# A change to a kernel

A Trainium2 kernel in raw Bass. Each change is traced through the code before it is run; then its result is given, and at the end why.

## The inputs

From the reference program:

~~~python
kernel_name = 'mk_conv_preact_d4_conv_nhwc768_r4_536b5c'
~~~

The reference program's inputs, by name, type and shape:

~~~text
x: float32 [1, 16, 16, 192]
L0_conv_qkv_w: float32 [192, 576]
L0_conv_qkv_b: float32 [576]
L0_conv_proj_w: float32 [192, 192]
L0_conv_proj_b: float32 [192]
L0_conv_rel_pos_h: float32 [31, 16]
L0_conv_rel_pos_w: float32 [31, 16]
L1_conv_wq: float32 [192, 192]
L1_conv_bq: float32 [192]
L1_conv_wk: float32 [192, 192]
L1_conv_bk: float32 [192]
L1_conv_wv: float32 [192, 192]
L1_conv_bv: float32 [192]
L1_conv_wo: float32 [192, 192]
L1_conv_bo: float32 [192]
L1_conv_attn_biases: float32 [12, 2]
L1_conv_ln1_g: float32 [192]
L1_conv_ln1_b: float32 [192]
L1_conv_ln3_g: float32 [192]
L1_conv_ln3_b: float32 [192]
L1_conv_w1: float32 [192, 768]
L1_conv_b1: float32 [768]
L1_conv_w2: float32 [768, 192]
L1_conv_b2: float32 [192]
L2_conv_registers: float32 [16, 192]
L2_conv_qkv_w: float32 [576, 192]
L2_conv_qkv_b: float32 [576]
L2_conv_out_w: float32 [192, 192]
L2_conv_out_b: float32 [192]
L3_conv_qkv_w: float32 [576, 192]
L3_conv_qkv_b: float32 [576]
L3_conv_proj_w: float32 [192, 192]
L3_conv_proj_b: float32 [192]
L3_conv_rel_pos_h: float32 [63, 16]
L3_conv_rel_pos_w: float32 [63, 16]
~~~

## The kernel

This version passes the check below. Parts that the changes do not touch are left out, as marked.

~~~python
from contextlib import ExitStack
import numpy as np
import concourse.bass as bass
from concourse import mybir
from concourse.alu_op_type import AluOpType as ALU
ACT = mybir.ActivationFunctionType
AX = mybir.AxisListType
F32 = mybir.dt.float32
F32R = mybir.dt.float32r
BF16 = mybir.dt.bfloat16
SIDE = 16
T = SIDE * SIDE
C = 192
CC = 96
NC = C // CC
HD = 16
NH = C // HD
HPC = CC // HD
P = 128
NG = 3
GH = 4
NPR = 6
DMA_WARM = (2, 3, 3, 2)
TURNS = ((0,), (1,), (2, 3), (4, 5), (6, 7), (8, 9, 10, 11))
COPIES = ((0,), (1,), (2, 3), (4, 5), (6, 7), (8, 9), (10, 11))
TURN_OF = {h: t for t, heads in enumerate(TURNS) for h in heads}
COPY_OF = {h: c for c, heads in enumerate(COPIES) for h in heads}
REG_SLOTS = (2, 6, 10)
REL_PARTS = ((0, 0, slice(0, NG)), (0, 1, slice(0, NG)), (1, 0, slice(0, NG)), (1, 1, slice(0, 1)), (1, 1, slice(1, NG)))
AFTER_MAXIMA = (8, 9)
COPIED_AFTER = {1: 2, 2: 3, 4: 4, 6: 5, 7: 6}
NREG = 16
FF = 768
FM = FF // P
KEY0 = NREG
REG1 = KEY0 + T
KW = REG1 + 32
REACH = (SIDE // 2 + 3) * SIDE
WINDOW = NREG + REACH
GN_GROUP = C // 32
GN_EPS = 1e-5
LN_EPS = 1e-5
NREL = 2 * SIDE - 1
QK_SCALE = HD ** -0.5
MASKED = -2.0 ** 100
LAYERS = 4
REL_LAYERS = (0, 3)
PAIRED = 64 + GH
TURNED = HD // 2 * HPC
KEYS_AT = 64
PACKED = KEYS_AT + TURNED
Q2 = NG * P
BLOCKS = 7
FREE = P - BLOCKS * HD
Q_HIGH, Q_LOW, Q_AGAIN, ROW_HIGH, COL_HIGH, ROW_LOW, COL_LOW = range(BLOCKS)
VEC = {name: 2 * n for n, name in enumerate(
    [f"bk{l}" for l in range(LAYERS)] + ["bkp"]
    + [f"{v}{l}" for l in range(LAYERS) for v in ("bq", "bo")] + ["bqp", "ln1g", "ln1b", "ln3g", "ln3b", "b2"])}
HOT_HALF = NH // 2
ZERO_HEADS = NH // 2
SCALED = ("w0", "w2", "w1", "wp", "w3")
def build(nc, a, out):
    with ExitStack() as ctx:
        def sb(name, shape, dt=F32):
            return ctx.enter_context(nc.sbuf_tensor(name, shape, dt))
        def key_column(l):
            return Q2 if l in REL_LAYERS else C
        def rows_of(stack, block, first=0, last=T):
            return stack[FREE + block:P:BLOCKS, :, first:last]
        def ps(name, shape):
            return ctx.enter_context(nc.psum_tensor(name, shape, F32))
        X = sb("X", [CC, NC, T])
        XN = sb("XN", [CC, NC, T])
        FL = sb("FL", [CC, NC, T])
        MV = sb("MV", [P, 2, 2])
        ST = sb("ST", [P, 2, 6])
        TN = sb("TN", [P, 2, C])
        EPS = sb("EPS", [P, 1])
        VE = sb("VE", [P, 2])
        Y0 = sb("Y0", [P, 2])
        YN = sb("YN", [P, 2])
        QF = sb("QF", [CC, NC, T])
        KF = sb("KF", [CC, NC, T])
        QH = sb("QH", [CC, NC, T], F32R)
        QL = sb("QL", [CC, NC, T], F32R)
        KH = sb("KH", [CC, NC, T], F32R)
        KL = sb("KL", [CC, NC, T], F32R)
        QHL = sb("QHL", [P, NG, T], F32R)
        RF = {part: sb(f"RF{part}", [TURNED, NC, T]) for part in "qk"}
        ROWH = sb("ROWH", [PAIRED, NG, T], F32R)
        ROWL = sb("ROWL", [PAIRED, NG, T], F32R)
        COLH = sb("COLH", [64, NG, T], F32R)
        COLL = sb("COLL", [64, NG, T], F32R)
        QS = [sb(f"QS{i}", [P, NH, T], F32R) for i in range(2)]
        KS = sb("KS", [P, NH, KW], F32R)
        VX = sb("VX", [P, 2, NH, 32])
        VR = sb("VR", [P, NH, 32])
        PR = sb("PR", [P, NPR, 2 * T])
        PG = [sb(f"PG{i}", [P, T]) for i in range(2)]
        NM = sb("NM", [P, len(TURNS), 2, 32], F32R)
        TURNED_U = sb("TURNED_U", [P, T // 32, 32])
        TURNED_O = sb("TURNED_O", [P, T // 32, 32])
        RD = sb("RD", [P, T // 32, 1])
        O = [sb(f"O{i}", [P, T]) for i in range(NG)]
        SUMS = sb("SUMS", [CC, NC, 2])
        SQUARED = sb("SQUARED", [CC, NC, T])
        GM = sb("GM", [CC, NC, 2])
        GT = sb("GT", [CC, 6, NC])
        WQKV = [sb(f"WQKV{l}", [CC, NC, key_column(l) + 2 * C]) for l in range(LAYERS)]
        WP = sb("WP", [CC, NC, NC * PACKED])
        WO = [sb(f"WO{l}", [P, NG, C]) for l in range(LAYERS)]
        VB = sb("VB", [P, LAYERS, C])
# ... lines 113 to 115 left out
        VECS = sb("VECS", [PACKED, 2 * len(VEC)])
        QBIAS = sb("QBIAS", [P, len(REL_LAYERS), NG])
        RELT = sb("RELT", [P, 4, GH * 32])
        RELH = sb("RELH", [P, 4, GH * 32], F32R)
        RELL = sb("RELL", [P, 4, GH * 32], F32R)
        ROPE = sb("ROPE", [PACKED, 2, T])
        GAVG = sb("GAVG", [CC, CC])
        HOT = sb("HOT", [P, T])
        PCOL = sb("PCOL", [P, 3])
        ABT = sb("ABT", [P, 2, NH])
        ABH = sb("ABH", [P, 2, NH], F32R)
        ABL = sb("ABL", [P, 2, NH])
        ABS = sb("ABS", [P, 3, NH])
        REGT = sb("REGT", [CC, NC, P])
        KRF = sb("KRF", [CC, NC, NREG])
        KRH = sb("KRH", [CC, NC, NREG], F32R)
        KRL = sb("KRL", [CC, NC, NREG], F32R)
        VRB = sb("VRB", [P, C])
        WARM = sb("WARM", [P, 512], BF16)
        IDF = sb("IDF", [P, P])
        IDR = sb("IDR", [P, P], F32R)
        RINGS = [[ps(f"RING{r}{i}", [P, 512]) for i in range(2)] for r in range(2)]
        PA = ps("PA", [P, 512])
        PB = ps("PB", [P, 512])
        PC = [ps(f"PC{i}", [P, 512]) for i in range(2)]
        def y_psum(i):
            return (PA, PB)[i][0:CC, 0:T]
        def stats_psum(i):
            return (PA, PB)[i][0:CC, 0:2]
        def tokens_psum(q):
            return PC[q][:, 0:C]
        def hidden(m):
            return PR[:, m // 2, m % 2 * T:(m % 2 + 1) * T]
        RING_OF = {"q": 1, "w": 1, "vr": 1, "r": 1, "e": 1, "f": 1}
        MAXIMA = [PB, RINGS[0][1], RINGS[0][0]]
        def ring_order(l):
            found = [("q", l, 0), ("w", l, 0)] if l in REL_LAYERS else []
            found += [("vr", 1, 0)] if l == 1 else []
            for h in range(NH):
                if l == 2 and h in REG_SLOTS:
                    found.append(("r", l, h // GH))
                if h not in AFTER_MAXIMA:
                    found.append(("e", l, h))
            if l == 1:
                found += [("f", l, m) for m in range(FM // 2)]
            return found
        def readers(kind, l, i):
            return {"e": [("probs", i + 1)], "r": [("reg probs", i + 1)],
                    "f": [("hid", 2 * i + 2)], "q": [("ql", NG)], "w": [("rel l", len(REL_PARTS))], "vr": [("vr", 1)]}[kind]
        uses = [[], []]
        for l in range(LAYERS):
            for use in ring_order(l):
                uses[RING_OF[use[0]]].append(use)
        number = {use: n for ring in uses for n, use in enumerate(ring)}
        def rel_bank(l, w, b):
            if w == 0:
                return PC[b]
            return slot("w", l, 0) if b else PA
        def rel_psum(l, w, b):
            if w == 0:
                return rel_bank(l, w, b)[0:PAIRED, 0:NG * P].rearrange("p (g r x) -> p g r x", g=NG, r=2)
            return rel_bank(l, w, b)[0:64, 0:NG * P].rearrange("p (c g r) -> p g r c", c=SIDE // 2, g=NG)
        def q_psum(l, g):
            return (PA, PC[1], slot("q", l, 0))[g][:, 0:T]
        def chunk_psum(part, l, i):
            return (PC[part == "k"] if i else PA if part == "q" else PB)[0:CC, 0:T]
        def swapped_rows(part):
            return slice(KEYS_AT, PACKED) if part == "k" else slice(0, TURNED)
        def swapped_psum(i):
            return (PC[0] if i else PA)[0:PACKED, T:2 * T]
        def by_parity(tile):
            return tile.rearrange("p (m r c) -> p r m c", m=SIDE // 2, r=2)
        def in_order(tile):
            return tile.rearrange("p (r m c) -> p m r c", r=2, m=SIDE // 2)
        def rel_part(tiles, w, b):
            if w == 0:
                return tiles[0][:, :, :].rearrange("p g (r b x) -> p b g r x", r=2, b=2)[:, b]
            return tiles[1][:, :, :].rearrange("p g (r b c) -> p b g r c", r=SIDE, b=2)[:, b]
        def reach(l, k):
            if l != 2:
                return slice(0, T)
            return slice(T - REACH, T) if k else slice(0, REACH)
        def half(tile, l, k):
            n = REACH if l == 2 else T
            return tile[:, k * n:(k + 1) * n]
        def turn_bank(t):
            return PC[1] if t in (1, 3) else PA
        def exponents(l, h):
            return RINGS[0][h % 2] if h in AFTER_MAXIMA else slot("e", l, h)
        def slot(*use):
            return RINGS[RING_OF[use[0]]][number[use] % 2]
        loads = [("x", X, "xT"), ("w0", WQKV[0], "w0"), ("hot", HOT, "hot"),
# ... lines 208 to 214 left out
        names += ["ident", "eps", "backgrounds", "warm", "keys zero", "act chain", "dve chain", "pool chain", "hot rows",
                  "one rows", "zero rows", "kr psum", "kr f", "kr parts", "kr stack", "vr psum", "vr", "ab cols",
                  "ab rows", "mask rows", "k scaled", "rel hi", "rel lo", "idr", "rows clear", "stored", "hid psum", "hid", "ff psum"]
        signals = {name: {l: count for l in range(LAYERS)} for name, count in {
            "squares": NC, "gstats": NC, "ve": NC, "gm": NC, "nv": NC, "y0": NC, "xn": 2,
            "v psum": 1, "max psum": NH, "max": NH, "v": 2, "mt psum": len(TURNS), "mt": len(COPIES),
            "scores": NH, "probs": NH, "pv": NH, "o": NG, "y psum": NC}.items()}
        signals |= {name: {l: NC for l in range(LAYERS)} for name in ("kh", "kl")}
        signals |= {"q psum": {0: NG, 1: NC, 2: NC, 3: NG}, "k psum": {l: NC for l in range(LAYERS)},
                    "turned": {1: 4 * NC}, "qf": {1: NC}, "kf": {1: NC},
                    "qh": {0: NG, 1: NC, 2: NC, 3: NG}, "ql": {0: NG, 1: NC, 2: NC, 3: NG},
                    "q stack": {0: 5 * 16, 1: 3 * 16, 2: 2 * 16, 3: 5 * 16},
                    "k stack": {l: (3 if l in REL_LAYERS else 2) * 16 for l in range(LAYERS)},
                    "later heads": {l: (1 if l in REL_LAYERS else 4) * 16 for l in range(LAYERS)}}
        signals |= {"later keys": {l: 2 * 16 for l in range(LAYERS)},
                    "first rows": {0: 4 * 16, 1: 16, 2: 2 * 16, 3: 4 * 16}}
        signals |= {"x": {l: 3 * NC if l == 1 else NC for l in range(LAYERS)}, "sums": {0: 1}}
        signals |= {name: {l: count for l in REL_LAYERS} for name, count in {
            "rel psum": 4, "rel h": len(REL_PARTS), "rel l": len(REL_PARTS), "second heads": 4 * 16, "third heads": 4 * 16,
# ... lines 234 to 239 left out
        sems = {name: ctx.enter_context(nc.semaphore(name.replace(" ", "_"))) for name in names}
        def sem(name):
            return sems[name]
        def upto(name, l, count):
            return sems[name], sum(c for k, c in signals[name].items() if k < l) + count
        def loaded(eng, *what):
            for name in what:
                eng.wait_ge(sem(f"{name} loaded"), 16)
        def vec(name, i, rows=slice(0, CC)):
            return VECS[rows, VEC[name] + i:VEC[name] + i + 1]
        block = ctx.enter_context(nc.Block())
        @block.sync
        def _(sync):
            def load(wanted):
                for name, tile, src in wanted:
                    dst = tile[:, :, :] if len(tile.shape) == 3 else tile[:, :]
                    sync.dma_start(dst, a[src]).then_inc(sem(f"{name} loaded"), 16)
            load(loads)
            for l in range(LAYERS):
                def move(signal, stack, src, done, count=None):
                    sync.wait_ge(*upto(signal, l, count or signals[signal][l]))
                    sync.dma_start(stack.bitcast(F32), src.bitcast(F32)).then_inc(sem(done), 16)
# ... lines 262 to 273 left out
                def move_group(signal, block, src, g, count):
                    move(signal, rows_of(queries, block)[:, g * GH:(g + 1) * GH], src[:, g, :],
                         ("q stack", "second heads", "third heads")[g], count)
                def high_queries(g):
                    for block in (Q_AGAIN, Q_HIGH):
                        move_group("qh", block, QHL[0:64], g, g + 1)
                def low_queries(g):
                    move_group("ql", Q_LOW, QHL[64:128], g, g + 1)
# ... lines 282 to 288 left out
                def row_terms(g):
                    for name, block, src in (("rel h", ROW_HIGH, ROWH), ("rel l", ROW_LOW, ROWL))[:2 if g else 1]:
                        for r in range(2):
                            places = slice(r * P, (r + 1) * P)
                            first = 0 if r else GH
                            move(name, rows_of(queries, block)[:, g * GH:(g + 1) * GH, places], src[first:first + 64, g, places],
                                 ("q stack", "second heads", "third heads")[g], 2)
# ... lines 296 to 306 left out
        def _(pool):
# ... lines 308 to 320 left out
            def background(n, tile, value):
                g.memset(tile, value).then_inc(sem("backgrounds"), 1)
                pool.wait_ge(sem("backgrounds"), n)
# ... lines 324 to 331 left out
            def scale_keys(name, w, first=C):
                loaded(pool, name)
                g.tensor_scalar(w[:, :, first:first + C], w[:, :, first:first + C], QK_SCALE, None, ALU.mult)\
                    .then_inc(sem("k scaled"), 1)
                pool.wait_ge(sem("k scaled"), 2 + SCALED.index(name))
# ... lines 337 to 339 left out
            def move_first_rows(l):
                if l == 2:
                    pool.wait_ge(*upto("ql", l, 1))
                    pool.dma_start(rows_of(QS[l % 2], Q_LOW)[:, 0:HPC].bitcast(F32), QL[:, 0, :].bitcast(F32))\
                        .then_inc(sem("first rows"), 16)
                pool.wait_ge(*upto("kh", l, 1))
                pool.dma_start(rows_of(KS, Q_LOW, KEY0, REG1)[:, 0:HPC].bitcast(F32), KH[:, 0, :].bitcast(F32))\
                    .then_inc(sem("first rows"), 16)
            def move_column_terms(l, g, done):
                heads = slice(g * GH, (g + 1) * GH)
                for name, block, src in (("rel h", COL_HIGH, COLH), ("rel l", COL_LOW, COLL)):
                    pool.wait_ge(*upto(name, l, 5 if g else 4))
                    pool.dma_start(rows_of(QS[l % 2], block)[:, heads].bitcast(F32), src[:, g, :].bitcast(F32))\
                        .then_inc(sem(done), 16)
            for l in range(LAYERS):
# ... lines 355 to 357 left out
                if l in REL_LAYERS:
                    for group, done in ((1, "second queries"), (2, "third queries")):
                        heads = slice(group * GH, (group + 1) * GH)
                        pool.wait_ge(*upto("qh", l, group + 1))
                        for block in (Q_AGAIN, Q_HIGH):
                            pool.dma_start(rows_of(QS[l % 2], block)[:, heads].bitcast(F32), QHL[0:64, group, :].bitcast(F32))\
                                .then_inc(sem(done), 16)
                        pool.wait_ge(*upto("ql", l, group + 1))
                        pool.dma_start(rows_of(QS[l % 2], Q_LOW)[:, heads].bitcast(F32), QHL[64:128, group, :].bitcast(F32))\
                            .then_inc(sem(done), 16)
                    pool.wait_ge(*upto("rel l", l, 2))
                    for r in range(2):
                        places = slice(r * P, (r + 1) * P)
# ... lines 371 to 377 left out
                if l == 0:
                    background(4, VR[:, :, :], 0.0)
                    loaded(pool, "abt", "pcol", "hot")
                    g.tensor_scalar(ABH[:, :, :], ABT[:, :, :], 1.0, None, ALU.mult).then_inc(sem("ab cols"), 1)
                    pool.wait_ge(sem("ab cols"), 1)
                    g.tensor_tensor(ABL[:, :, :], ABT[:, :, :], ABH[:, :, :].bitcast(F32), ALU.subtract).then_inc(sem("ab cols"), 1)
                    g.tensor_scalar(ABS[:, 0:2, :], ABH[:, :, :].bitcast(F32), PCOL[:, 0:1], None, ALU.mult).then_inc(sem("ab cols"), 1)
                    pool.wait_ge(sem("ab cols"), 3)
                    g.tensor_scalar(ABL[:, :, :], ABL[:, :, :], PCOL[:, 1:2], None, ALU.mult).then_inc(sem("ab cols"), 1)
                    pool.wait_ge(sem("ab cols"), 4)
                    g.tensor_tensor(ABS[:, 0:2, :], ABS[:, 0:2, :], ABL[:, :, :], ALU.add).then_inc(sem("ab cols"), 1)
                    pool.wait_ge(sem("ab cols"), 5)
                    g.tensor_tensor(ABS[:, 2, :], ABS[:, 0, :], ABS[:, 1, :], ALU.subtract).then_inc(sem("ab cols"), 1)
                    pool.wait_ge(sem("ab cols"), 6)
                    for h in range(NH):
                        g.tensor_scalar(QS[1][:, h, :], HOT[:, :], ABS[:, 2, h:h + 1], ABS[:, 1, h:h + 1], ALU.mult, ALU.add).then_inc(sem("ab rows"), 1)
                        pool.wait_ge(sem("ab rows"), h + 1)
                    scale_keys("w2", WQKV[2])
# ... lines 396 to 400 left out
                        if m < NC - 1:
                            ins.then_inc(sem("pool chain"), 1)
                            pool.wait_ge(sem("pool chain"), 2)
                    ins.then_inc(sem("k scaled"), 1)
                    pool.wait_ge(sem("k scaled"), 2 + SCALED.index("wp"))
                    scale_keys("w3", WQKV[3], Q2)
                if l == 1:
                    pool.wait_ge(sem("ab rows"), NH)
                    move_first_rows(1)
                    pool.wait_ge(sem("turned"), 6)
                    g.tensor_tensor(QF[0:TURNED, 1, :], QF[0:TURNED, 1, :], RF["q"][:, 1, :], ALU.add).then_inc(sem("qf"), 1)
                    pool.wait_ge(*upto("qh", 1, 2))
                    g.tensor_tensor(QL[:, 1, :], QF[:, 1, :], QH[:, 1, :].bitcast(F32), ALU.subtract).then_inc(sem("ql"), 1)
                    pool.wait_ge(*upto("scores", 0, NH))
                    pool.wait_ge(sem("kr parts"), 2)
                    for col in (0, REG1):
                        for block, src in ((Q_HIGH, KRH), (Q_LOW, KRH), (Q_AGAIN, KRL)):
                            for i in range(NC):
                                pool.dma_start(rows_of(KS, block, col, col + NREG)[:, i * HPC:(i + 1) * HPC], src[:, i, :])\
# ... lines 420 to 424 left out
        def _(act):
            n = [0]
            def link(ins):
                n[0] += 1
                ins.then_inc(sem("act chain"), 1)
                act.wait_ge(sem("act chain"), n[0])
            A = nc.scalar.activation
            def rel_parts():
                loaded(act, "relt")
                A(RELH[:, :, :], RELT[:, :, :], ACT.Copy).then_inc(sem("rel hi"), 1)
            def hot_rows():
                loaded(act, "hot")
                A(KS[:, 0:HOT_HALF, KEY0:REG1], HOT[:, None, :].to_broadcast([P, HOT_HALF, T]), ACT.Copy)\
                    .then_inc(sem("hot rows"), 1)
            def register_keys():
                act.wait_ge(sem("kr psum"), 1)
                for i in range(NC):
                    A(KRF[:, i, :], RINGS[0][1][0:CC, i * NREG:(i + 1) * NREG], ACT.Identity,
                      bias=vec("bk2", i)).then_inc(sem("kr f"), 1)
            def squares(l):
                if l == 0:
                    loaded(act, "x")
                for i in range(NC):
                    if l:
                        act.wait_ge(*upto("x", l - 1, signals["x"][l - 1] - NC + i + 1))
                    A(SQUARED[:, i, :], X[:, i, :], ACT.Square, accum_out=SUMS[:, i, 1:2]).then_inc(sem("squares"), 1)
            def rsqrt_gn(l):
                if l == 0:
                    act.wait_ge(sem("eps"), 1)
                for i in range(NC):
                    act.wait_ge(*upto("ve", l, i + 1))
                    link(A(GT[:, 1, i:i + 1], GT[:, 0, i:i + 1], ACT.Ln, scale=-1.0, bias=EPS[0:CC, :]))
                    A(GT[:, 2, i:i + 1], GT[:, 1, i:i + 1], ACT.Exp, scale=-0.5).then_inc(sem("y0"), 1)
            def layer_norm(t):
                act.wait_ge(*upto("ln stats", t, 2))
                A(Y0[:, :], MV[:, :, 1], ACT.Ln, bias=EPS[:, :]).then_inc(sem("ln ln"), 1)
                act.wait_ge(*upto("ln ln", t, 1))
                A(Y0[:, :], Y0[:, :], ACT.Exp, scale=-0.5).then_inc(sem("ln y0"), 1)
                g, b = ("ln1g", "ln1b") if t == 1 else ("ln3g", "ln3b")
                act.wait_ge(*upto("ln back", t, 1))
                A(XN[:, 0, :], y_psum(0), ACT.Identity, bias=vec(b, 0), scale=vec(g, 0)).then_inc(sem("ni"), 1)
            def k_high(l, i):
                act.wait_ge(*upto("k psum", l, i + 1))
                A(KH[:, i, :], chunk_psum("k", l, i), ACT.Identity, bias=vec(f"bk{l}", i)).then_inc(sem("kh"), 1)
            def move_keys(l, i):
                act.wait_ge(*upto("kh", l, i + 1))
                heads = slice(i * HPC, (i + 1) * HPC)
                for block in (Q_HIGH, Q_LOW) if i else (Q_HIGH,):
                    act.dma_start(rows_of(KS, block, KEY0, REG1)[:, heads].bitcast(F32), KH[:, i, :].bitcast(F32))\
                        .then_inc(sem("later keys" if i else "k stack"), 16)
            def queries_keys(l):
                if l == 1:
                    for i in range(NC):
                        act.wait_ge(*upto("qf", 1, i + 1))
                        A(QH[:, i, :], QF[:, i, :], ACT.Copy).then_inc(sem("qh"), 1)
                        act.wait_ge(*upto("kf", 1, i + 1))
                        A(KH[:, i, :], KF[:, i, :], ACT.Copy).then_inc(sem("kh"), 1)
                        move_keys(l, i)
# ... lines 483 to 505 left out
            def maxima(l, c):
                heads = COPIES[c]
                t = TURN_OF[heads[0]]
                act.wait_ge(*upto("mt psum", l, t + 1))
                A(QS[l % 2][0:GH, heads[0]:heads[-1] + 1, :], turn_bank(t)[0:GH, None, 0:T].to_broadcast([GH, len(heads), T]),
                  ACT.Copy).then_inc(sem("mt"), 1)
            def probs(l, h):
                act.wait_ge(*upto("scores", l, h + 1))
                if h >= NPR:
                    act.wait_ge(*upto("pv", l, h - NPR + 1))
                n = 2 * (REACH if l == 2 else T)
                A(PR[:, h % NPR, 0:n], exponents(l, h)[:, 0:n], ACT.Exp).then_inc(sem("probs"), 1)
            def reg_probs(l, g):
                act.wait_ge(*upto("reg psum", l, g + 1))
                if g >= 2:
                    act.wait_ge(*upto("pv", l, GH * (g - 1)))
                A(PG[g % 2][:, :], slot("r", l, g)[:, 0:T], ACT.Exp).then_inc(sem("reg probs"), 1)
# ... lines 523 to 525 left out
            for l in range(LAYERS):
# ... lines 527 to 543 left out
                if l == 1:
# ... lines 545 to 547 left out
                    for m in range(FM):
                        act.wait_ge(sem("hid psum"), m // 2 + 1)
                        A(hidden(m), slot("f", 1, m // 2)[:, m % 2 * T:(m % 2 + 1) * T], ACT.Gelu, bias=B1[:, m:m + 1])\
                            .then_inc(sem("hid"), 1)
                    act.preload_act_table_set("natural_log_exp_and_others")
            act.wait_ge(*upto("x", 3, NC))
            act.dma_start(out[:, 1, :], X[:, 1, :]).then_inc(sem("stored"), 16)
        @block.vector
        def _(dve):
            n = [0]
            def link(ins):
                n[0] += 1
                ins.then_inc(sem("dve chain"), 1)
                dve.wait_ge(sem("dve chain"), n[0])
            V = nc.vector
            def selectors():
                dve.wait_ge(sem("ident"), 1)
                V.tensor_copy(IDR[:, :], IDF[:, :]).then_inc(sem("idr"), 1)
            def rel_parts():
                dve.wait_ge(sem("rel hi"), 1)
                V.tensor_tensor(RELL[:, :, :], RELT[:, :, :], RELH[:, :, :].bitcast(F32), ALU.subtract)\
                    .then_inc(sem("rel lo"), 1)
            def group_norm(l, dst):
                if l == 0:
                    V.tensor_reduce(SUMS[:, :, 0], X[:, :, :], AX.X, ALU.add).then_inc(sem("sums"), 1)
                def row(n, i):
                    return GT[:, n, i:i + 1]
                def variance(i):
                    dve.wait_ge(*upto("gstats", l, i + 1))
                    mean, square = stats_psum(i)[:, 0:1], stats_psum(i)[:, 1:2]
                    V.tensor_scalar(row(0, i), mean, mean, square, ALU.mult, ALU.subtract).then_inc(sem("ve"), 1)
                    V.tensor_copy(GM[:, i, :], stats_psum(i)).then_inc(sem("gm"), 1)
                def half_variance(i):
                    dve.wait_ge(*upto("ve", l, i + 1))
                    V.tensor_scalar(row(3, i), row(0, i), -GN_EPS, 0.5, ALU.add, ALU.mult).then_inc(sem("nv"), 1)
                def inverse_root(i):
                    dve.wait_ge(*upto("y0", l, i + 1))
                    dve.wait_ge(*upto("nv", l, i + 1))
                    link(V.tensor_scalar(row(4, i), row(2, i), row(2, i), row(3, i), ALU.mult, ALU.mult))
                    link(V.scalar_tensor_tensor(out=row(5, i), in0=row(4, i), scalar=1.5, in1=row(2, i),
                                                op0=ALU.add, op1=ALU.mult))
                def applied(i):
                    dve.wait_ge(*upto("gm", l, i + 1))
                    V.tensor_scalar(dst[:, i, :], X[:, i, :], GM[:, i, 0:1], row(5, i),
                                    ALU.subtract, ALU.mult).then_inc(sem("xn"), 1)
                variance(0)
                half_variance(0)
# ... lines 595 to 600 left out
            def layer_norm(t):
# ... lines 602 to 607 left out
                dve.wait_ge(*upto("ln stats", t, 2))
                V.tensor_scalar(VE[:, :], MV[:, :, 1], LN_EPS, None, ALU.add).then_inc(sem("ln ve"), 1)
                dve.wait_ge(*upto("ln ve", t, 1))
                dve.wait_ge(*upto("ln y0", t, 1))
# ... lines 612 to 614 left out
                V.scalar_tensor_tensor(out=YN[:, :], in0=YN[:, :], scalar=1.5, in1=Y0[:, :],
                                       op0=ALU.add, op1=ALU.mult).then_inc(sem("ln yn"), 1)
                dve.wait_ge(*upto("ln yn", t, 1))
                for q in range(2):
                    V.tensor_scalar(TN[:, q, :], tokens_psum(q), MV[:, q, 0:1], YN[:, q:q + 1], ALU.subtract, ALU.mult)\
                        .then_inc(sem("ln normed"), 1)
                g, b = ("ln1g", "ln1b") if t == 1 else ("ln3g", "ln3b")
                dve.wait_ge(*upto("ln back", t, 2))
                V.tensor_scalar(XN[:, 1, :], y_psum(1), vec(g, 1), vec(b, 1), ALU.mult, ALU.add).then_inc(sem("nj"), 1)
            def hi_lo(src, hi, lo, src_ready, hi_signal, hi_ready, lo_signal):
                dve.wait_ge(*src_ready)
                V.tensor_copy(hi, src).then_inc(sem(hi_signal), 1)
                dve.wait_ge(*hi_ready)
                V.tensor_tensor(lo, src, hi.bitcast(F32), ALU.subtract).then_inc(sem(lo_signal), 1)
            def rotated(part, i, dst, done):
                dve.wait_ge(*upto(f"{part} psum", 1, i + 1))
                V.scalar_tensor_tensor(out=dst[:, i, :], in0=chunk_psum(part, 1, i), scalar=vec(f"b{part}1", i),
                                       in1=ROPE[0:CC, 0, :], op0=ALU.add, op1=ALU.mult).then_inc(sem("turned"), 1)
                rows = swapped_rows(part)
                V.scalar_tensor_tensor(out=RF[part][:, i, :], in0=swapped_psum(i)[rows], scalar=vec(f"b{part}p", i, rows),
                                       in1=ROPE[rows, 1, :], op0=ALU.add, op1=ALU.mult).then_inc(sem("turned"), 1)
                if part == "k" or i == 0:
                    dve.wait_ge(sem("turned"), 4 * i + (4 if part == "k" else 2))
                    V.tensor_tensor(dst[0:TURNED, i, :], dst[0:TURNED, i, :], RF[part][:, i, :], ALU.add).then_inc(sem(done), 1)
            def rotated_low(part, i, src, hi, lo):
                dve.wait_ge(*upto(f"{part}h", 1, i + 1))
                V.tensor_tensor(lo[:, i, :], src[:, i, :], hi[:, i, :].bitcast(F32), ALU.subtract)\
                    .then_inc(sem(f"{part}l"), 1)
            def queries_keys(l):
                def low_part(lo, part, hi, bias, ready, done, i):
                    dve.wait_ge(*upto(ready, l, i + 1))
                    V.scalar_tensor_tensor(out=lo[:, i, :], in0=chunk_psum(part, l, i),
                                           scalar=vec(bias, i), in1=hi[:, i, :].bitcast(F32), op0=ALU.add,
                                           op1=ALU.subtract).then_inc(sem(done), 1)
                if l == 1:
                    loaded(dve, "rope")
                    for i in range(NC):
                        rotated("q", i, QF, "qf")
                        rotated("k", i, KF, "kf")
                        if i == 0:
                            dve.wait_ge(*upto("qf", 1, 1))
                            rotated_low("q", 0, QF, QH, QL)
                        else:
                            value_columns(1)
                        rotated_low("k", i, KF, KH, KL)
                else:
                    if l == 2:
# ... lines 662 to 664 left out
                    else:
                        for g in range(NG):
                            dve.wait_ge(*upto("qh", l, g + 1))
                            V.scalar_tensor_tensor(out=QHL[64:128, g, :], in0=q_psum(l, g)[64:128],
                                                   scalar=QBIAS[64:128, REL_LAYERS.index(l), g:g + 1],
                                                   in1=QHL[64:128, g, :].bitcast(F32), op0=ALU.add, op1=ALU.subtract)\
                                .then_inc(sem("ql"), 1)
                        low_part(KL, "k", KH, f"bk{l}", "kh", "kl", 0)
                if l in REL_LAYERS:
                    for n_part, (w, b, groups) in enumerate(REL_PARTS):
                        dve.wait_ge(*upto("rel h", l, n_part + 1))
                        V.tensor_tensor(rel_part((ROWL, COLL), w, b)[:, groups], rel_psum(l, w, b)[:, groups],
                                        rel_part((ROWH, COLH), w, b)[:, groups].bitcast(F32), ALU.subtract).then_inc(sem("rel l"), 1)
                    low_part(KL, "k", KH, f"bk{l}", "kh", "kl", 1)
            def value_columns(l):
                dve.wait_ge(*upto("v psum", l, 1))
                if l == 0:
                    loaded(dve, "vb0")
                    dve.wait_ge(sem("backgrounds"), 1)
                for c in range(2):
                    V.tensor_tensor(VX[:, c, :, 0:HD], RINGS[0][0][:, c * C:(c + 1) * C].rearrange("p (h d) -> p h d", h=NH),
                                    VB[:, l, :].rearrange("p (h d) -> p h d", h=NH), ALU.add).then_inc(sem("v"), 1)
            def maximum(l, h):
                dve.wait_ge(*upto("max psum", l, h + 1))
                n_keys = WINDOW if l == 2 else T
                V.tensor_reduce(NM[:, TURN_OF[h], :, h % GH],
                                MAXIMA[h % 3][:, 0:2 * n_keys].rearrange("p (q k) -> p q k", q=2),
                                AX.X, ALU.max, negate=True).then_inc(sem("max"), 1)
            def normalised(l, g):
                dve.wait_ge(*upto("pv", l, GH * (g + 1)))
                link(V.transpose(TURNED_U[:, :, :].rearrange("p b r -> p (b r)"), PC[g % 2][:, 0:T]))
                link(V.reciprocal(RD[:, :, :], TURNED_U[:, :, HD:HD + 1]))
                link(V.tensor_tensor(TURNED_O[:, :, :], TURNED_U[:, :, :], RD[:, :, :].to_broadcast([P, T // 32, 32]),
                                     ALU.mult))
                V.transpose(O[g][:, :], TURNED_O[:, :, :].rearrange("p b r -> p (b r)")).then_inc(sem("o"), 1)
            def hot_rows():
                loaded(dve, "hot")
                V.tensor_copy(KS[:, HOT_HALF:NH, KEY0:REG1], HOT[:, None, :].to_broadcast([P, NH - HOT_HALF, T]))\
                    .then_inc(sem("hot rows"), 1)
            def registers():
                hi_lo(KRF[:, :, :], KRH[:, :, :], KRL[:, :, :], (sem("kr f"), NC), "kr parts", (sem("kr parts"), 1),
                      "kr parts")
                dve.wait_ge(sem("vr psum"), 1)
                loaded(dve, "vb")
                V.tensor_tensor(VRB[:, :], slot("vr", 1, 0)[:, 0:C], VB[:, 2, :], ALU.add).then_inc(sem("vr"), 1)
            def register_values():
                dve.wait_ge(sem("vr"), 1)
                dve.wait_ge(sem("backgrounds"), 4)
                loaded(dve, "pcol")
                for j in range(GH):
                    q = slice(32 * j, 32 * j + 32)
                    V.tensor_scalar(VR[q, j:NH:GH, 0:HD],
                                    VRB[q, :].rearrange("p (h d) -> p h d", h=NH)[:, j:NH:GH], PCOL[q, 2:3], None,
                                    ALU.mult).then_inc(sem("vr"), 1)
                    V.tensor_copy(VR[q, j:NH:GH, HD:32], PCOL[q, 2:3, None].to_broadcast([32, NG, HD]))\
                        .then_inc(sem("vr"), 1)
            V.memset(QS[0][0:FREE, ZERO_HEADS:NH, :].bitcast(F32), 0.0).then_inc(sem("zero rows"), 1)
            selectors()
# ... lines 723 to 764 left out
        def _(pe):
            M = nc.tensor.matmul
            def keep_warm(bank, n):
                for _ in range(n):
                    M(bank, WARM[:, 0:P], WARM[:, :], start=True, stop=True)
            def take(*use):
                if number[use] >= 2:
                    former = uses[RING_OF[use[0]]][number[use] - 2]
                    for name, count in readers(*former):
                        pe.wait_ge(*upto(name, former[1], count))
                return slot(*use)
            def chunk_ready(ready, k):
                pe.wait_ge(*ready[k])
            def project(dst, w, c0, ready):
                for k in range(NC):
                    chunk_ready(ready, k)
                    ins = M(dst, w[:, k, c0:c0 + CC], XN[:, k, :], start=(k == 0), stop=(k == NC - 1))
                return ins
            def relative(l, w):
                if w == 0:
                    pe.wait_ge(sem("rel lo"), 1)
                    pe.wait_ge(*upto("ql", l, NG))
                else:
                    take("w", l, 0)
                table = 2 * REL_LAYERS.index(l) + w
                if w == 0:
                    for m in range(SIDE // 2):
                        terms = rel_bank(l, w, m // 4)[0:PAIRED, 0:NG * P].rearrange("p (g r m c) -> p m g r c", g=NG, r=2, m=SIDE // 4)
                        queries = QHL[:, :, :].rearrange("p g (r m c) -> p m g r c", r=2, m=SIDE // 2)[:, m]
                        for part in (RELH, RELL):
                            lhsT = part[:, table, (SIDE - 2 - 2 * m) * GH:(NREL - 2 * m) * GH]
                            ins = M(terms[:, m % 4], lhsT, queries, start=(part is RELH), stop=(part is RELL), skip_group_check=True)
                        if m % 4 == 3:
                            ins.then_inc(sem("rel psum"), 1)
                    return
                for i in range(SIDE):
                    terms = rel_bank(l, w, i // 8)[0:64, i % 8 * NG * SIDE:(i % 8 + 1) * NG * SIDE]
                    queries = QHL[:, :, i:T:SIDE]
                    for part in (RELH, RELL):
                        lhsT = part[:, table, (SIDE - 1 - i) * GH:(NREL - i) * GH]
                        ins = M(terms.rearrange("p (g c) -> p g c", g=NG), lhsT, queries, start=(part is RELH),
                                stop=(part is RELL))
                    if i % 8 == 7:
                        ins.then_inc(sem("rel psum"), 1)
            def value_chunk(l, c):
                s = RINGS[0][0][:, c * C:(c + 1) * C]
                for k in range(NC):
                    ins = M(s, XN[:, k, c * P:(c + 1) * P], WQKV[l][:, k, key_column(l) + C:key_column(l) + 2 * C],
                            start=(k == 0), stop=(k == NC - 1))
                if c:
                    ins.then_inc(sem("v psum"), 1)
# ... lines 816 to 837 left out
            def turn_maxima(l, t):
                pe.wait_ge(*upto("max", l, TURNS[t][-1] + 1))
                if t == 0:
                    pe.wait_ge(sem("idr"), 1)
                if t == 1:
                    pe.wait_ge(*upto("kl", l, NC))
                if t >= 2:
                    former = TURNS[t - 1 if t == len(TURNS) - 1 else t - 2]
                    pe.wait_ge(*upto("mt", l, COPY_OF[former[-1]] + 1))
                for q in range(2):
                    ins = M(turn_bank(t)[0:32, q * P:(q + 1) * P], NM[:, t, q, :], IDR[:, :], start=True, stop=True)
                ins.then_inc(sem("mt psum"), 1)
            def reg_scores(l, g):
                s = take("r", l, g)
                pe.wait_ge(*upto("mt", l, COPY_OF[GH * g + GH - 1] + 1))
                for j in range(GH):
                    dst = s[32 * j:32 * j + 32, 0:T]
                    ins = M(dst, KS[:, GH * g + j, REG1:KW].bitcast(F32), QS[l % 2][:, GH * g + j, :].bitcast(F32),
                            start=True, stop=True)
                ins.then_inc(sem("reg psum"), 1)
            def scores(l, h):
                if h in AFTER_MAXIMA:
                    pe.wait_ge(*upto("max", l, NH))
                    s = exponents(l, h)
                else:
                    s = take("e", l, h)
                pe.wait_ge(*upto("mt", l, COPY_OF[h] + 1))
                for k in range(2):
                    ins = M(half(s, l, k), KS[:, h, KEY0 + k * P:KEY0 + (k + 1) * P], QS[l % 2][:, h, reach(l, k)],
                            start=True, stop=True)
                ins.then_inc(sem("scores"), 1)
# ... lines 869 to 875 left out
                        pe.wait_ge(sem("vr"), 1 + 2 * GH)
# ... lines 877 to 880 left out
                def columns(h):
                    return PC[g % 2][32 * (h % GH):32 * (h % GH) + 32, 0:T]
# ... lines 883 to 890 left out
            def out_project(l, g):
                if g == 0:
                    loaded(pe, f"wo{l}")
                pe.wait_ge(*upto("o", l, g + 1))
                for m in range(NC):
                    ins = M(y_psum(m), WO[l][:, g, m * CC:(m + 1) * CC], in_order(O[g][:, :]) if l in REL_LAYERS else O[g][:, :], start=(g == 0),
                            stop=(g == NG - 1), skip_group_check=True)
                    if g == NG - 1:
                        ins.then_inc(sem("y psum"), 1)
            def register_keys():
                s = RINGS[0][1]
                pe.wait_ge(sem("k scaled"), 2 + SCALED.index("w2"))
                for m in range(NC):
                    for k in range(NC):
                        ins = M(s[0:CC, m * NREG:(m + 1) * NREG], WQKV[2][:, k, C + m * CC:C + (m + 1) * CC],
                                REGT[:, k, 0:NREG], start=(k == 0), stop=(k == NC - 1))
                ins.then_inc(sem("kr psum"), 1)
            def register_values():
                loaded(pe, "w2", "regt")
                s = take("vr", 1, 0)
                for k in range(NC):
                    ins = M(s[:, 0:C], REGT[:, k, :], WQKV[2][:, k, 2 * C:3 * C], start=(k == 0), stop=(k == NC - 1))
                ins.then_inc(sem("vr psum"), 1)
            def layer_norm(t, free, ready, n_ready):
                for k in range(NC):
                    pe.wait_ge(ready, n_ready - NC + k + 1)
                    for q in range(2):
                        ins = M(tokens_psum(q)[:, k * CC:(k + 1) * CC], FL[:, k, q * P:(q + 1) * P], IDF[0:CC, 0:CC], start=True, stop=True)
# ... lines 919 to 929 left out
            for l in range(LAYERS):
# ... lines 931 to 955 left out
                if l in REL_LAYERS:
# ... lines 957 to 967 left out
                    pe.wait_ge(sem("k scaled"), 2 + SCALED.index(f"w{l}"))
                    project(chunk_psum("k", l, 0), WQKV[l], Q2, ready).then_inc(sem("k psum"), 1)
                else:
                    if l == 1:
                        loaded(pe, "wp")
                    pe.wait_ge(sem("k scaled"), 2 + SCALED.index("wp" if l == 1 else f"w{l}"))
                    if l == 2:
                        for k in range(NC):
                            chunk_ready(ready, k)
                            for part, c0 in (("q", 0), ("k", C)):
                                ins = M(chunk_psum(part, l, 0), WQKV[l][:, k, c0:c0 + CC], XN[:, k, :], start=(k == 0),
                                        stop=(k == NC - 1), skip_group_check=True)
                                if k == NC - 1:
                                    ins.then_inc(sem(f"{part} psum"), 1)
                    for m in range(1 if l == 2 else 0, NC):
                        for part, c0 in (("q", m * CC), ("k", C + m * CC)):
                            last = project(chunk_psum(part, l, m), WQKV[l], c0, ready)
                            if l == 1 and part == "q":
                                for k in range(NC):
                                    chunk_ready(ready, k)
                                    last = M(swapped_psum(m), WP[:, k, m * PACKED:(m + 1) * PACKED], XN[:, k, :],
                                             start=(k == 0), stop=(k == NC - 1))
                            last.then_inc(sem(f"{part} psum"), 1)
                if l in REL_LAYERS:
                    for w in range(2):
                        relative(l, w)
                        keep_warm(RINGS[0][1][:, :], 2 if w else 1)
                    pe.wait_ge(*upto("rel l", l, 2))
                    project(chunk_psum("k", l, 1), WQKV[l], Q2 + CC, ready).then_inc(sem("k psum"), 1)
                for c in range(2):
                    value_chunk(l, c)
                if l == 0:
# ... lines 1000 to 1084 left out
                        pe.wait_ge(sem("hid"), c + 1)
# ... lines 1086 to 1090 left out
def layouts(inp):
# ... lines 1092 to 1097 left out
    def qk_order(l, w):
        by_head = order_turned if l == 1 else order
        q = w[..., np.tile(order2, (1, 2)).reshape(Q2)] if l in REL_LAYERS else w[..., by_head]
        k = w[..., C + by_head]
        return np.concatenate([q, k, w[..., 2 * C:]], -1)
    def chunks(w):
        return np.ascontiguousarray(w.reshape(NC, CC, -1).transpose(1, 0, 2))
    def column(v):
        return v.reshape(NC, CC).T
    def by_quadrant(w):
        padded = np.zeros((NG, GH, 32, C), f32)
        padded[:, :, :HD] = w.reshape(NG, GH, HD, C)
        return np.ascontiguousarray(padded.transpose(1, 2, 0, 3).reshape(P, NG, C))
    def swapped(w):
        return w.reshape(*w.shape[:-1], NH, 2, HD // 2)[..., ::-1, :].reshape(w.shape)
    def toeplitz(rel):
        t = np.zeros((2, HD, GH, 32, GH), f32)
        for j in range(GH):
            t[:, :, j, :NREL, j] = rel[:NREL][::-1].T
        return t.reshape(P, GH * 32)
    L = {k: np.asarray(v) for k, v in inp.items()}
# ... lines 1119 to 1126 left out
    def packed(q, k):
        both = np.zeros((*q.shape[:-1], NC, PACKED), f32)
        for w, first in ((q, 0), (k, KEYS_AT)):
            turned = swapped(w)[..., order_turned].reshape(*w.shape[:-1], NC, CC)[..., :TURNED]
            both[..., first:first + TURNED] = turned
        return both
# ... lines 1133 to 1137 left out
    for name, rows in (("bqp", slice(0, TURNED)), ("bkp", slice(KEYS_AT, PACKED))):
# ... lines 1139 to 1186 left out
def kernel(**inputs):
    import concourse.bacc as bacc
    from concourse.bass_utils import run_bass_kernel_spmd
    nc = bacc.Bacc("TRN2", target_bir_lowering=False, num_devices=1)
    arrays = layouts(inputs)
    args = {name: nc.dram_tensor(f"in_{name}", v.shape, F32, kind="ExternalInput").ap() for name, v in arrays.items()}
    out = nc.dram_tensor("out_xT", (CC, NC, T), F32, kind="ExternalOutput").ap()
    build(nc, args, out)
    r = run_bass_kernel_spmd(nc, [{f"in_{name}": v for name, v in arrays.items()}], core_ids=[0])
    got = r.results[0]["out_xT"]
    return got.transpose(2, 1, 0).reshape(1, SIDE, SIDE, C)
~~~

## The check

Each version is built for the chip and then run in the instruction-level simulator with its race detector on. The run must end, and the outputs must be finite and agree with the reference within bounds. A version can fail by a data race, a semaphore race, a deadlock, NaN or inf, wrong values, a read of memory that it has not written, or a refusal by the build. The simulator fills memory that was never written with NaN and refuses most reads of bytes that still belong to an earlier tile.

## Change 1, to the kernel above

~~~diff
--- before.py
+++ after.py
@@ -221,7 +221,7 @@
             "scores": NH, "probs": NH, "pv": NH, "o": NG, "y psum": NC}.items()}
         signals |= {name: {l: NC for l in range(LAYERS)} for name in ("kh", "kl")}
         signals |= {"q psum": {0: NG, 1: NC, 2: NC, 3: NG}, "k psum": {l: NC for l in range(LAYERS)},
-                    "turned": {1: 4 * NC}, "qf": {1: NC}, "kf": {1: NC},
+                    "turned": {1: 4 * NC}, "swapped psum": {1: NC}, "qf": {1: NC}, "kf": {1: NC},
                     "qh": {0: NG, 1: NC, 2: NC, 3: NG}, "ql": {0: NG, 1: NC, 2: NC, 3: NG},
                     "q stack": {0: 5 * 16, 1: 3 * 16, 2: 2 * 16, 3: 5 * 16},
                     "k stack": {l: (3 if l in REL_LAYERS else 2) * 16 for l in range(LAYERS)},
@@ -407,7 +407,7 @@
                 if l == 1:
                     pool.wait_ge(sem("ab rows"), NH)
                     move_first_rows(1)
-                    pool.wait_ge(sem("turned"), 6)
+                    pool.wait_ge(sem("turned"), 7)
                     g.tensor_tensor(QF[0:TURNED, 1, :], QF[0:TURNED, 1, :], RF["q"][:, 1, :], ALU.add).then_inc(sem("qf"), 1)
                     pool.wait_ge(*upto("qh", 1, 2))
                     g.tensor_tensor(QL[:, 1, :], QF[:, 1, :], QH[:, 1, :].bitcast(F32), ALU.subtract).then_inc(sem("ql"), 1)
@@ -626,15 +626,18 @@
                 V.tensor_copy(hi, src).then_inc(sem(hi_signal), 1)
                 dve.wait_ge(*hi_ready)
                 V.tensor_tensor(lo, src, hi.bitcast(F32), ALU.subtract).then_inc(sem(lo_signal), 1)
+            def swapped_turned(i):
+                dve.wait_ge(*upto("swapped psum", 1, i + 1))
+                for part in "qk":
+                    rows = swapped_rows(part)
+                    V.scalar_tensor_tensor(out=RF[part][:, i, :], in0=swapped_psum(i)[rows], scalar=vec(f"b{part}p", i, rows),
+                                           in1=ROPE[rows, 1, :], op0=ALU.add, op1=ALU.mult).then_inc(sem("turned"), 1)
             def rotated(part, i, dst, done):
                 dve.wait_ge(*upto(f"{part} psum", 1, i + 1))
                 V.scalar_tensor_tensor(out=dst[:, i, :], in0=chunk_psum(part, 1, i), scalar=vec(f"b{part}1", i),
                                        in1=ROPE[0:CC, 0, :], op0=ALU.add, op1=ALU.mult).then_inc(sem("turned"), 1)
-                rows = swapped_rows(part)
-                V.scalar_tensor_tensor(out=RF[part][:, i, :], in0=swapped_psum(i)[rows], scalar=vec(f"b{part}p", i, rows),
-                                       in1=ROPE[rows, 1, :], op0=ALU.add, op1=ALU.mult).then_inc(sem("turned"), 1)
                 if part == "k" or i == 0:
-                    dve.wait_ge(sem("turned"), 4 * i + (4 if part == "k" else 2))
+                    dve.wait_ge(sem("turned"), 4 * i + (4 if part == "k" else 3))
                     V.tensor_tensor(dst[0:TURNED, i, :], dst[0:TURNED, i, :], RF[part][:, i, :], ALU.add).then_inc(sem(done), 1)
             def rotated_low(part, i, src, hi, lo):
                 dve.wait_ge(*upto(f"{part}h", 1, i + 1))
@@ -649,6 +652,7 @@
                 if l == 1:
                     loaded(dve, "rope")
                     for i in range(NC):
+                        swapped_turned(i)
                         rotated("q", i, QF, "qf")
                         rotated("k", i, KF, "kf")
                         if i == 0:
@@ -980,14 +984,14 @@
                                 if k == NC - 1:
                                     ins.then_inc(sem(f"{part} psum"), 1)
                     for m in range(1 if l == 2 else 0, NC):
+                        if l == 1:
+                            for k in range(NC):
+                                chunk_ready(ready, k)
+                                ins = M(swapped_psum(m), WP[:, k, m * PACKED:(m + 1) * PACKED], XN[:, k, :],
+                                        start=(k == 0), stop=(k == NC - 1))
+                            ins.then_inc(sem("swapped psum"), 1)
                         for part, c0 in (("q", m * CC), ("k", C + m * CC)):
-                            last = project(chunk_psum(part, l, m), WQKV[l], c0, ready)
-                            if l == 1 and part == "q":
-                                for k in range(NC):
-                                    chunk_ready(ready, k)
-                                    last = M(swapped_psum(m), WP[:, k, m * PACKED:(m + 1) * PACKED], XN[:, k, :],
-                                             start=(k == 0), stop=(k == NC - 1))
-                            last.then_inc(sem(f"{part} psum"), 1)
+                            project(chunk_psum(part, l, m), WQKV[l], c0, ready).then_inc(sem(f"{part} psum"), 1)
                 if l in REL_LAYERS:
                     for w in range(2):
                         relative(l, w)
~~~

### Trace

1. The diff, hunk by hunk.
 - Signals: adds `"swapped psum": {1: NC}`, a new name with two increments at layer 1.
 - Pool: the wait on `turned` before the `QF[0:TURNED, 1, :]` add goes from 6 to 7.
 - Vector: new `swapped_turned(i)` waits for `swapped psum`, then computes both `RF["q"]` and `RF["k"]` from `swapped_psum(i)`. `rotated` loses its RF instruction, and its `turned` wait for q becomes `4 * i + 3`.
 - Vector, `queries_keys`: calls `swapped_turned(i)` ahead of both `rotated` calls.
 - Tensor: at l == 1 the `WP` matmuls come before the q projection and carry `swapped psum`. The q and k projections each increment their own signal directly.

2. Shapes. HPC = 96 // 16 = 6, TURNED = 8 * 6 = 48, PACKED = 64 + 48 = 112, T = 256. `swapped_psum(0)` is `PA[0:112, 256:512]`, and `swapped_psum(1)` is `PC[0][0:112, 256:512]`. `chunk_psum("q", 1, 0)` is `PA[0:96, 0:256]` and `chunk_psum("q", 1, 1)` is `PC[0][0:96, 0:256]`. The k chunks are in PB and `PC[1]`. Each tensor `[P, 512]` of fp32 is 2 KiB per partition, exactly one bank. The swapped product and the q chunk of one m therefore share a bank.

3. Does the `turned` count still name the right instructions? Vector order at i = 0: RF q gives 1, RF k gives 2, q gives 3, wait 3, add into QF; k gives 4, wait 4, add into KF. At i = 1: RF q 5, RF k 6, q 7, then k 8 and wait 4 + 4 = 8. For q at i = 1 the branch `if part == "k" or i == 0` is not taken, and pool does that add after `turned` reaches 7, which covers RF q (5) and q (7). All eight increments come from the one vector queue, which the Trainium skill calls strict FIFO, so value 7 means the first seven. The counts close.

4. Does `swapped psum` exist as a semaphore? `sems` is built from `names`; the lines that may add the keys of `signals` are partly left out. The printed names do not hold `turned` either, yet `sem("turned")` is used, so nothing printed shows a fault here. Undecided by the printed lines.

5. Could there be a deadlock? The tensor queue gains no wait: the repeated `chunk_ready(ready, k)` was there before, and the projections require it too. Its increments come in the order swapped 1, q 1, k 1, swapped 2, q 2, k 2. Vector asks for swapped 1, q 1, k 1, swapped 2, q 2, k 2. The order matches, and the k low part at i = 0 waits for `kh`, produced by scalar from `kf`. No cycle.

6. Do the new operands hold? RF inputs are as before: `swapped_psum(i)[rows]`, `VECS` and `ROPE` at rows 0:48 or 64:112. There is one PSUM input per instruction, and the SBUF inputs start in the same quadrant. `WP` is guarded by `loaded(pe, "wp")` and the `k scaled` wait, both ahead of the loop. The `rope` load is waited for before `swapped_turned(0)`. Legal, and written before being read.

7. Does the changed start order disturb accumulation? The swapped group is `start=(k == 0)`, `stop=(k == NC - 1)` and is finished before the q group starts. The q start clears written bits over the bank's quadrants, not data, as the Trainium skill's PSUM page states. No later swapped matmul accumulates in that m. The values would be right if the accesses were apart.

8. Are the accesses apart? At m = 0 the tensor queue issues two matmuls into `PA[0:112, 256:512]`, and the second does `ins.then_inc(sem("swapped psum"), 1)`. It goes straight on to `project(chunk_psum(part, l, m), ...)` for q: two matmuls into `PA[0:96, 0:256]`. Between them only `chunk_ready` stands, already satisfied; no wait on `turned` is there.

9. On the vector side, `dve.wait_ge(*upto("swapped psum", 1, i + 1))` is met at 1, and the next instruction reads `PA[0:48, 256:512]`, then `PA[64:112, 256:512]`. The wait for `q psum` comes only afterwards, in `rotated`. The two reads cover quadrants 0, 1, 2 and 3; the q matmuls write quadrants 0 to 2 of the same bank. The byte ranges are disjoint (columns 256:512 against 0:256), but the bank is one.

10. Is disjointness of columns enough? The Trainium skill's PSUM page says that a tensor-engine write and a vector read in one bank and quadrant at once raise `PSUM_COLLISION`, also at disjoint columns, and that PSUM must be guarded by bank and quadrant rather than by address. Columns do not save it.

11. Could another chain order them? For vector first: the q projection would need a wait on `turned` or on something after it; none is printed in that loop. For tensor first: vector would need `q psum` before the RF reads; its first such wait is in `rotated("q", 0, ...)`, after them. Neither direction is ordered.

12. The removed arrangement had `last.then_inc` on the swapped matmul after the q projection, so `q psum` announced the end of both writes to the bank. Vector read either half only after that. Moving the RF reads to the earlier signal drops exactly that order.

13. Trip i = 1: swapped goes to `PC[0]` columns 256:512, then q to `PC[0]` columns 0:256. Vector arrives later, after `rotated_low("k", 0, ...)`, but that waits for `kh` 1, which depends only on k chunk 0 in PB. The q projection of m = 1 is thus still unordered with the RF reads. Same fault again, less likely to overlap in time.

14. The k side: `rotated("k", 0)` reads PB after `k psum` 1, while tensor then writes `PC[0]`. Different banks, no conflict.

15. Weighing. Counts, start flags, operands and waits close. The first thing met is in layer 1 at m = 0: vector reads of PA's upper half against the q projection's writes to PA's lower half, with the vector read released exactly when those writes begin. The lack of order holds on every schedule, and the m = 1 case in `PC[0]` repeats it. The forecast is a PSUM bank conflict, reported as a data race; the remaining doubt is whether disjoint bytes in one bank are reported.

Verdict before the run: it fails with a data race (chance of passing: 12 in 100).

### Result

The version failed with a data race.

~~~text
PsumBankConflict: PSUM bank conflict (core 0): DVE READ(PA) and the earlier PE WRITE(PA) both use PSUM bank 4, partitions 0-31, and nothing orders them: the earlier instruction is PE instruction #209 and engine DVE is only synchronized with PE instructions through #207.
Prior Instruction I-1504 :  PE Matmult wait:S[nj]>=1 out=[dt.float32@PA_set:[[512, 96], [1, 256]]] in=[dt.float32@XN_set+256:[[512, 96], [1, 256]], dt.float32@WQKV1_set+576:[[1152, 96], [1, 96]]] start_tensor_calc=False stop_tensor_calc=True tile_size=(128, 128) tile_position=(0, 0)  update:S[q_psum]++1
Current Instruction I-864 : DVE TensorScalarPtr wait:S[swapped_psum]>=1 out=[dt.float32@RFq_set:[[512, 48], [1, 256]]] in=[dt.float32@PA_set+256:[[512, 48], [1, 256]], dt.float32@VECS_set+26:[[38, 48], [1, 1]], dt.float32@ROPE_set+256:[[512, 48], [1, 256]]] op0=AluOpType.add reverse0=False op1=AluOpType.mult reverse1=False apply_transpose=False is_tensor_scalar_addr=False is_scalar_tensor_tensor=True is_tensor_tensor_scan=False negate_second_output=False  update:S[turned]++1
~~~

## Trying a fix

Steps 8 to 13 found this fault. In the message, PE instruction #209, I-1504, writes `PA` for q and increments `q_psum`; DVE I-864, released by `swapped_psum` and synchronized only through #207, reads PA columns from 256. A wait on `turned` must separate them, likewise for `PC[0]`.

~~~diff
--- before.py
+++ after.py
@@ -991,5 +991,8 @@
                                         start=(k == 0), stop=(k == NC - 1))
                             ins.then_inc(sem("swapped psum"), 1)
-                        for part, c0 in (("q", m * CC), ("k", C + m * CC)):
+                        parts = (("q", m * CC), ("k", C + m * CC))
+                        for part, c0 in (parts[::-1] if l == 1 else parts):
+                            if l == 1 and part == "q":
+                                pe.wait_ge(sem("turned"), 4 * m + 2)
                             project(chunk_psum(part, l, m), WQKV[l], c0, ready).then_inc(sem(f"{part} psum"), 1)
                 if l in REL_LAYERS:
~~~

At layer 1 the k projection, in PB or `PC[1]`, follows the swapped product, and q waits for both RF reads: `turned` 2, then 6. Vector reaches those counts before asking for the q product of the same m, so no cycle appears. All `turned` increments come from its one queue. The early signal stays useful, with k in another bank. The remaining risk is a left-out line that takes `k psum` to imply the q product, or a later hidden conflict. Chance of passing: 88 in 100.

The patched version passed the check.

The run confirms that no reported conflict or deadlock is left; the patched version was not run on a chip. The wait on `turned` cures the fault in both banks. It gives up the overlap of the q projection with the RF reads, but k may overlap them. The reversed order was not tested alone and is not proven necessary. "A wait on `turned` must separate them" is too strong: a separate bank would do too.

## Why change 1 failed

The deciding rule is that two engines must be ordered per bank and 32-partition quadrant, whatever the columns; it comes from the Trainium skill's PSUM page, and the run agrees. Before the change, `last.then_inc` followed both groups, so `q psum` covered both. The page measures such an overlap as `PSUM_COLLISION` with mostly wrong reads, so on a chip that error, and possibly wrong values, would be expected when the accesses overlap; not run there.

The trace in hindsight. The forecast was right, by the true cause; steps 8 to 11 decided it.

Step 13 is false where it says that `kh` 1 "depends only on k chunk 0 in PB". `KH[:, 0, :]` is copied from `KF`, whose add takes `RF["k"][:, 0, :]`, read from PA's upper half, and scalar first waits for `qf`. Its finding stands: none of these orders the m = 1 q projection. The message does not name that pair; the patched version orders it, since that projection waits for `turned` 6.

Step 4 rested on partly left-out `names`; the message's `S[swapped_psum]` shows the semaphore exists. Step 15's doubt is settled: disjoint bytes in one bank are reported.

To carry over. When a change splits one completion signal so that a vector or scalar read starts earlier, check whether the matmuls issued after the new signal write the same PSUM bank and quadrants, even at other columns, with no wait that orders them after the read.
